# A change to a kernel

A Trainium2 kernel in Tile. Each change is traced through the code before it is run; then its result is given, and at the end why.

## The inputs

From the reference program:

~~~python
kernel_name = 'mk_decoder_preln_d4_seqx_r4_38baa7'
~~~

The reference program's inputs, by name, type and shape:

~~~text
x: float32 [16, 128, 256]
ctx_768: float32 [16, 128, 192]
L0_attn_Wq: float32 [256, 256]
L0_attn_bq: float32 [256]
L0_attn_Wk: float32 [256, 256]
L0_attn_bk: float32 [256]
L0_attn_Wv: float32 [256, 256]
L0_attn_bv: float32 [256]
L0_attn_Wo: float32 [256, 256]
L0_attn_bo: float32 [256]
L0_xattn_Wq: float32 [256, 256]
L0_xattn_bq: float32 [256]
L0_xattn_Wk: float32 [192, 256]
L0_xattn_bk: float32 [256]
L0_xattn_Wv: float32 [192, 256]
L0_xattn_bv: float32 [256]
L0_xattn_Wo: float32 [256, 256]
L0_xattn_bo: float32 [256]
L0_xattn_ln_gamma: float32 [256]
L0_xattn_ln_beta: float32 [256]
L0_ffn_Wr: float32 [256, 32]
L0_ffn_br: float32 [32]
L0_ffn_Wg_s: float32 [256, 128]
L0_ffn_bg_s: float32 [128]
L0_ffn_Wu_s: float32 [256, 128]
L0_ffn_bu_s: float32 [128]
L0_ffn_Wd_s: float32 [128, 256]
L0_ffn_bd_s: float32 [256]
L0_ffn_Wg: float32 [32, 256, 128]
L0_ffn_bg: float32 [32, 128]
L0_ffn_Wu: float32 [32, 256, 128]
L0_ffn_bu: float32 [32, 128]
L0_ffn_Wd: float32 [32, 128, 256]
L0_ffn_bd: float32 [32, 256]
L1_attn_W_q: float32 [256, 256]
L1_attn_W_k: float32 [256, 256]
L1_attn_W_v: float32 [256, 256]
L1_attn_W_o: float32 [256, 256]
L1_attn_centers: float32 [16, 64, 16]
L1_attn_log_scales: float32 [16, 64]
L1_attn_amplitudes: float32 [16, 64]
L1_xattn_Wq: float32 [256, 1024]
L1_xattn_Wk: float32 [192, 1024]
L1_xattn_Wv: float32 [192, 1024]
L1_xattn_Wo: float32 [1024, 256]
L1_xattn_bo: float32 [256]
L1_ffn_w_gate: float32 [1024, 256]
L1_ffn_w_up: float32 [1024, 256]
L1_ffn_w_down: float32 [256, 1024]
L2_attn_norm_w: float32 [256]
L2_attn_out_w_blk: float32 [256, 512]
L2_attn_out_b_blk: float32 [256]
L2_attn_f_in_w: float32 [1288, 256]
L2_attn_f_conv_w: float32 [768, 4]
L2_attn_f_conv_b: float32 [768]
L2_attn_f_dt_bias: float32 [8]
L2_attn_f_A_log: float32 [8]
L2_attn_f_D: float32 [8]
L2_attn_f_gnorm_w: float32 [512]
L2_attn_f_out_w: float32 [256, 512]
L2_attn_b_in_w: float32 [1288, 256]
L2_attn_b_conv_w: float32 [768, 4]
L2_attn_b_conv_b: float32 [768]
L2_attn_b_dt_bias: float32 [8]
L2_attn_b_A_log: float32 [8]
L2_attn_b_D: float32 [8]
L2_attn_b_gnorm_w: float32 [512]
L2_attn_b_out_w: float32 [256, 512]
L2_xattn_Wq: float32 [256, 512]
L2_xattn_Wk: float32 [192, 512]
L2_xattn_Wv: float32 [192, 512]
L2_xattn_Wout: float32 [512, 256]
L2_xattn_bout: float32 [256]
L2_ffn_Wg: float32 [256, 8]
L2_ffn_W1: float32 [8, 256, 512]
L2_ffn_W2: float32 [8, 512, 256]
L3_attn_proj_w: float32 [256, 256]
L3_attn_proj_b: float32 [256]
L3_attn_wq: float32 [16, 16, 16]
L3_attn_wk: float32 [16, 16, 16]
L3_xattn_Wq: float32 [256, 512]
L3_xattn_Wk: float32 [192, 512]
L3_xattn_Wv: float32 [192, 512]
L3_xattn_Wo: float32 [512, 256]
L3_xattn_bo: float32 [256]
L3_ffn_W_fc: float32 [1024, 256]
L3_ffn_b_fc: float32 [1024]
L3_ffn_A_fc: float32 [16, 256]
L3_ffn_B_fc: float32 [1024, 16]
L3_ffn_W_proj: float32 [256, 1024]
L3_ffn_b_proj: float32 [256]
L3_ffn_A_proj: float32 [16, 1024]
L3_ffn_B_proj: float32 [256, 16]
~~~

## The kernel

This version passes the check below. Parts that the changes do not touch are left out, as marked.

~~~python
from contextlib import ExitStack
import concourse.bass as bass
import concourse.tile as tile
from concourse import bass_isa, mybir
from concourse.masks import make_identity
from concourse._compat import with_exitstack
F = mybir.dt.float32
BF = mybir.dt.bfloat16
U32 = mybir.dt.uint32
AF = mybir.ActivationFunctionType
ALU = mybir.AluOpType
AX = mybir.AxisListType
PSUM = bass.MemoryType.PSUM
P = 128
B = 16
T = B * P
DM = 256
DC = 192
NG = 4
GB = B // NG
GT = GB * P
EPS = 1e-5
MAGIC = 12582912.0
NEG = -1.0e30
class Decoder:
    def __init__(self, ctx, tc, a, out):
        self.tc, self.nc, self.a, self.out = tc, tc.nc, a, out
        nc = self.nc
        pool = lambda name, bufs, **k: ctx.enter_context(tc.tile_pool(name=name, bufs=bufs, **k))
        self.const = pool("const", 1)
        self.wp = pool("weights", 1)
        self.hp = pool("hidden", 1)
        self.sm = pool("small", 4)
        self.open_psum()
        self.flip = 0
        const = self.const
        self.x = []
        xv = a["x"].rearrange("(g b s) d -> g s b d", b=GB, s=P)
        for g in range(NG):
            xt = const.tile([P, GB, DM], F, tag=f"x{g}", name=f"x{g}")
            nc.sync.dma_start(out=xt, in_=xv[g])
            self.x.append(xt)
        self.col = const.tile([P, a["cols"].shape[1]], F, tag="cols", name="cols")
        nc.sync.dma_start(out=self.col, in_=a["cols"])
        self.ident = const.tile([P, P], F, tag="ident", name="ident")
        make_identity(nc, self.ident)
        self.identb = const.tile([P, P], BF, tag="identb", name="identb")
        nc.vector.tensor_copy(self.identb, self.ident)
        self.ones = const.tile([P, P], F, tag="ones", name="ones")
        nc.gpsimd.memset(self.ones, 1.0)
        self.eps = const.tile([P, 1], F, tag="eps", name="eps")
        nc.gpsimd.memset(self.eps, EPS)
        self.tri = {}
        for name, step, mult in (("up", 1, -1), ("low", -1, 1)):
            t = const.tile([P, P], F, tag=f"tri_{name}", name=f"tri_{name}")
            nc.gpsimd.affine_select(
                out=t, in_=self.ones, pattern=[[step, P]], compare_op=ALU.is_ge, fill=0.0, base=0, channel_multiplier=mult
            )
            self.tri[name] = t
        self.hmask = const.tile([P, 8], F, tag="hmask", name="hmask")
        nc.gpsimd.affine_select(
            out=self.hmask, in_=self.ones[:, 0:8], pattern=[[-16, 8]], compare_op=ALU.is_ge, fill=0.0, base=0, channel_multiplier=1
        )
        nc.gpsimd.affine_select(
            out=self.hmask, in_=self.hmask, pattern=[[16, 8]], compare_op=ALU.is_ge, fill=0.0, base=15, channel_multiplier=-1
        )
        self.par = const.tile([P, 2], F, tag="par", name="par")
        nc.vector.tensor_reduce(self.par, self.hmask.rearrange("p (h two) -> p two h", two=2), AX.X, ALU.add)
        self.bc = const.tile([P, a["bcast"].shape[1]], F, tag="bcast", name="bcast")
        nc.sync.dma_start(out=self.bc, in_=a["bcast"].to_broadcast([P, a["bcast"].shape[1]]))
        self.ctx0 = const.tile([P, T], F, tag="ctx0", name="ctx0")
        self.ctx1 = const.tile([DC - P, T], F, tag="ctx1", name="ctx1")
    def open_psum(self):
        self.psum = ExitStack()
        self.ps = self.psum.enter_context(self.tc.tile_pool(name="psum", bufs=1, space=PSUM))
    def close_psum(self):
        self.psum.close()
    def b1(self, name="b1"):
        return self.ps.tile([P, 512], F, tag="b1", name=name, bufs=4)
    def b2(self, name="b2"):
        return self.ps.tile([P, 1024], F, tag="b2", name=name, bufs=2)
    def small(self, shape, name, dt=F, bufs=None):
        return self.sm.tile(shape, dt, tag=f"{name}_{'x'.join(map(str, shape))}", name=name, bufs=bufs)
    def evac(self, out, in_):
        self.flip ^= 1
        if self.flip:
            self.nc.vector.tensor_copy(out, in_)
        else:
            self.nc.scalar.copy(out, in_)
    def slot(self, shape, name):
        return self.wp.tile(shape, F, tag="w8", name=name, bufs=7)
    def load_into(self, dst, key):
        src = self.a[key]
        rows = src.shape[0]
        full = rows // P
        self.nc.sync.dma_start(out=dst[:, 0:full, :], in_=src[0 : full * P, :].rearrange("(c p) n -> p c n", p=P))
        if rows % P:
            self.nc.sync.dma_start(out=dst[0 : rows % P, full, :], in_=src[full * P : rows, :])
    def load(self, key, chunks=None):
        rows, n = self.a[key].shape
        w = self.slot([P, -(-rows // P), n], key)
        self.load_into(w, key)
        return w
    def load4(self, keys):
        w = self.slot([P, len(keys), 2, DM], keys[0])
        for i, key in enumerate(keys):
            self.load_into(w[:, i], key)
        return [w[:, i] for i in range(len(keys))]
    def row(self, key):
        r = self.wp.tile([1, DM], F, tag="row", name=key, bufs=6)
        self.nc.sync.dma_start(out=r, in_=self.a[key])
        return r
    def brow(self, wk, key):
        r = wk.tile([P, DM], F, tag=key, name=key)
        self.nc.sync.dma_start(out=r, in_=self.a[key].to_broadcast([P, DM]))
        return r
    def c(self, name):
        lo, n = COLS[name]
        return self.col[:, lo : lo + n]
    def b(self, name):
        lo, n = BCAST[name]
        return self.bc[:, lo : lo + n]
    def mm(self, out, pairs, bias=None):
        n = len(pairs)
        for i, (lhsT, rhs) in enumerate(pairs):
            self.nc.tensor.matmul(out, lhsT, rhs, start=i == 0, stop=i == n - 1 and bias is None)
        if bias is not None:
            self.nc.tensor.matmul(out, self.ones[0:1, 0 : out.shape[0]], bias, start=False, stop=True)
    def ctx_l(self, w, lo, hi, cols):
        return [(w[:, 0, lo:hi], self.ctx0[:, cols]), (w[0 : DC - P, 1, lo:hi], self.ctx1[:, cols])]
    def ctx_r(self, w, lo, hi, cols):
        return [(self.ctx0[:, cols], w[:, 0, lo:hi]), (self.ctx1[:, cols], w[0 : DC - P, 1, lo:hi])]
    def transpose_group(self, src, dst, width=DM, shift=None):
        for k in range(width // P):
            ps = self.b1("tr")
            for t in range(GB):
                self.nc.tensor.transpose(ps[:, t * P : (t + 1) * P], src[:, t, k * P : (k + 1) * P], self.ident)
            if shift is None:
                self.evac(dst[:, k, :], ps)
            else:
                self.nc.vector.tensor_scalar(dst[:, k, :], ps, shift, None, ALU.add)
    def rsqrt(self, out, in_, scale=1.0):
        self.nc.scalar.activation(out, in_, AF.Sqrt, bias=self.eps[:, 0:1], scale=scale)
        self.nc.vector.reciprocal(out, out)
    def norm_tokens(self, src, dst, engine=None):
        nc = self.nc
        st = self.small([P, GB, 6], "bnst")
        mv = self.small([P, GB, 2], "bnmv")
        rs = self.small([P, GB], "rstd")
        for t in range(GB):
            nc.vector.bn_stats(st[:, t, :], src[:, t, :])
            nc.vector.bn_aggr(mv[:, t, :], st[:, t, :])
        self.rsqrt(rs, mv[:, :, 1])
        for t in range(GB):
            (engine or nc.vector).tensor_scalar(
                dst[:, t, :], src[:, t, :], mv[:, t, 0:1], rs[:, t : t + 1], ALU.subtract, ALU.mult
            )
    def layernorm(self, g, engine=None):
        h = self.hp.tile([P, GB, DM], F, tag="h", name="h", bufs=2)
        self.norm_tokens(self.x[g], h, engine)
        return h
    def hidden_T(self, h, shift=None):
        hT = self.hp.tile([P, 2, GT], F, tag="hT", name="hT", bufs=5)
        self.transpose_group(h, hT, shift=shift)
        return hT
    def add_x(self, g, t, ps):
        self.nc.vector.tensor_tensor(self.x[g][:, t, :], self.x[g][:, t, :], ps, ALU.add)
    def project_out(self, wk, c, wo, bias, done):
        nch = c.shape[1] // P
        cT = wk.tile([P, nch, P], F, tag="cT", name="cT", bufs=2)
        for k0 in range(0, nch, 4):
            k1 = min(nch, k0 + 4)
            ps = self.b1("ctr")
            for k in range(k0, k1):
                self.nc.tensor.transpose(ps[:, (k - k0) * P : (k - k0 + 1) * P], c[:, k * P : (k + 1) * P], self.ident)
            self.evac(cT[:, k0:k1, :].rearrange("p c n -> p (c n)"), ps[:, 0 : (k1 - k0) * P])
        po = self.b1("proj")[:, 0:DM]
        self.mm(po, [(cT[:, k, :], wo[:, k, :]) for k in range(nch)], bias)
        done(po)
    def values16(self, wk, pairs_of, bias):
        nc = self.nc
        v = wk.tile([P, GB, 16, 17], F, tag="v16", name="v16", bufs=2)
        nc.gpsimd.memset(v[:, :, :, 16:17], 1.0)
        for t in range(GB):
            ps = self.b1("v")[:, 0:DM]
            self.mm(ps, pairs_of(t), bias)
            self.evac(v[:, t, :, 0:16], ps.rearrange("p (h d) -> p h d", h=16))
        return v
    def values32(self, wk, pairs, bias):
        nc = self.nc
        v = wk.tile([P, 16, 32], F, tag="v32", name="v32", bufs=6)
        nc.gpsimd.memset(v[:, :, 16:32], 0.0)
        nc.gpsimd.memset(v[:, :, 16:17], 1.0)
        ps = self.b1("v")[:, 0:DM]
        self.mm(ps, pairs)
        nc.vector.tensor_tensor(
            v[:, :, 0:16], ps.rearrange("p (h d) -> p h d", h=16), bias.rearrange("p (h d) -> p h d", h=16), ALU.add
        )
        return v
    def maxima16(self, qb, kbm, s):
        nc = self.nc
        nm = self.small([P, 2, 4, 2], "nm", BF)
        tiles = [self.b1("s16") for _ in range(4)]
        for ps in tiles:
            nc.tensor.matmul(ps, self.identb, self.cmask, start=True, stop=False)
        for half in range(2):
            for r in range(4):
                rows = slice(32 * r, 32 * r + 32)
                nc.tensor.matmul(
                    tiles[r][:, 256 * half : 256 * half + 256].rearrange("p (a k) -> p a k", a=2),
                    qb[rows, half, s],
                    kbm[rows, half, :, s],
                    start=False,
                    stop=half == 1,
                )
        for r in range(4):
            nc.vector.tensor_reduce(
                nm[:, :, r, :], tiles[r].rearrange("p (h a k) -> p h a k", h=2, a=2), AX.X, ALU.max, negate=True
            )
        return nm
    def exponentials16(self, wk, qm, kT, s, scale, nm):
        nc = self.nc
        tiles = [self.b2("st16").rearrange("p (r h a q) -> p r h a q", r=2, h=2, a=2) for _ in range(2)]
        for half in range(2):
            for r in range(4):
                rows = slice(32 * r, 32 * r + 32)
                nc.tensor.matmul(
                    tiles[r // 2][:, r % 2, half],
                    kT[rows, half, s],
                    qm[rows, half, :, s],
                    start=half == 0,
                    stop=half == 1 and nm is None,
                )
        if nm is not None:
            for r in range(4):
                for half in range(2):
                    for i in range(2):
                        nc.tensor.matmul(
                            tiles[r // 2][:, r % 2, half, i],
                            nm[:, half, r, i : i + 1].to_broadcast([P, P]),
                            self.identb,
                            start=False,
                            stop=half == 1 and i == 1,
                        )
        es = []
        for i, st in enumerate(tiles):
            e = wk.tile([P, 2, 2, 2, P], F, tag=f"e16{i}", name=f"e16{i}", bufs=2)
            nc.scalar.activation(
                e.rearrange("p r h a q -> p (r h a q)"), st.rearrange("p r h a q -> p (r h a q)"), AF.Exp, scale=scale
            )
            if nm is not None:
                flat = e.rearrange("p r h a q -> p (r h a) q")
                nc.gpsimd.affine_select(
                    out=flat, in_=flat, pattern=[[0, 8], [1, P]], compare_op=ALU.is_ge, fill=0.0, base=0, channel_multiplier=-1
                )
            es.append(e)
        return es
    def combine16(self, wk, es, v, wo, done):
        nc = self.nc
        ps = self.b1("o16")
        for k, (half, i) in enumerate(((0, 0), (1, 0), (0, 1), (1, 1))):
            n = 2 * half + i
            for j in range(4):
                nc.tensor.matmul(
                    ps[32 * j : 32 * j + 32, n * P : (n + 1) * P],
                    v[:, 4 * n + j, :],
                    es[i][:, j // 2, half, j % 2, :],
                    start=k == 0,
                    stop=k == 3,
                )
        o = wk.tile([P, 512], F, tag="oT", name="oT", bufs=2)
        nc.scalar.copy(o, ps)
        ps = self.b1("o16t")
        for n in range(4):
            nc.tensor.transpose(ps[:, n * P : (n + 1) * P], o[:, n * P : (n + 1) * P], self.ident)
        po = ps.rearrange("p (h d) -> p h d", h=16)
        c = wk.tile([P, DM], F, tag="c", name="c", bufs=2)
        r = self.small([P, 16], "rsum")
        nc.vector.reciprocal(r, po[:, :, 16])
        nc.vector.tensor_tensor(
            c.rearrange("p (h d) -> p h d", h=16), po[:, :, 0:16], r.unsqueeze(2).to_broadcast([P, 16, 16]), ALU.mult
        )
        self.project_out(wk, c, wo, None, done)
    def staggered(self, prologue, maxima, exponentials, combine):
        state = {0: prologue(0)}
        nm = maxima(state[0], 0, 0) if maxima else None
        last = None
        for n in range(B):
            g, t = divmod(n, GB)
            es = exponentials(state[g], g, t, nm)
            if t == GB - 2 and g + 1 < NG:
                state[g + 1] = prologue(g + 1)
            if maxima and n + 1 < B:
                nm = maxima(state[(n + 1) // GB], (n + 1) // GB, (n + 1) % GB)
            if last is not None:
                combine(*last)
            last = state[g], g, t, es
        combine(*last)
    def normalize(self, c, po, heads, d, eps=None):
        nc = self.nc
        r = self.small([P, heads], "rsum")
        if eps is None:
            nc.vector.reciprocal(r, po[:, :, d])
        else:
            nc.vector.tensor_scalar(r, po[:, :, d], eps, None, ALU.add)
            nc.vector.reciprocal(r, r)
        nc.vector.tensor_tensor(
            c.rearrange("p (h d) -> p h d", h=heads), po[:, :, 0:d], r.unsqueeze(2).to_broadcast([P, heads, d]), ALU.mult
        )
    def l0_attn(self):
        nc = self.nc
        wq, wk_, wv, wo = self.load4(["L0_attn_Wq", "L0_attn_Wk", "L0_attn_Wv", "L0_attn_Wo"])
        self.nc.sync.dma_start(out=self.ctx0, in_=self.a["ctxT"][0:P, :])
        self.nc.sync.dma_start(out=self.ctx1, in_=self.a["ctxT"][P:DC, :])
        with self.tc.tile_pool(name="l0a", bufs=1) as wk:
            bv, bo = self.brow(wk, "L0_attn_bv"), self.brow(wk, "L0_attn_bo")
            cm = wk.tile([P, 4, P], BF, tag="cmask", name="cmask")
            nc.gpsimd.memset(cm, 0.0)
            nc.gpsimd.affine_select(
                out=cm, in_=cm, pattern=[[0, 4], [-1, P]], compare_op=ALU.is_ge, fill=NEG, base=0, channel_multiplier=1
            )
            self.cmask = cm.rearrange("p h k -> p (h k)")
            bqm = wk.tile([P, 2, 2], F, tag="bqm", name="bqm")
            nc.vector.tensor_tensor(
                bqm,
                self.c("L0_attn_bq").unsqueeze(2).to_broadcast([P, 2, 2]),
                self.par.unsqueeze(1).to_broadcast([P, 2, 2]),
                ALU.mult,
            )
            bk = self.c("L0_attn_bk")
            T4 = lambda t: slice(t * P, (t + 1) * P)
            def prologue(g):
                hT = self.hidden_T(self.layernorm(g))
                nc.gpsimd.tensor_tensor(self.x[g], self.x[g], bo.unsqueeze(1).to_broadcast([P, GB, DM]), ALU.add)
                qm = wk.tile([P, 2, 2, GT], F, tag="qm", name="qm", bufs=2)
                qb = wk.tile([P, 2, GT], BF, tag="qb", name="qb", bufs=2)
                kT = wk.tile([P, 2, GT], F, tag="kT", name="kT", bufs=2)
                kbm = wk.tile([P, 2, 2, GT], BF, tag="kbm", name="kbm", bufs=1)
                for half in range(2):
                    cols = slice(half * P, (half + 1) * P)
                    ps = self.b1("qT")
                    self.mm(ps, [(wq[:, k, cols], hT[:, k, :]) for k in range(2)])
                    nc.vector.tensor_scalar(
                        qm[:, half, 0, :], ps, self.c("L0_attn_bq")[:, half : half + 1], self.par[:, 0:1], ALU.add, ALU.mult
                    )
                    nc.scalar.activation(
                        qm[:, half, 1, :], ps, AF.Identity, scale=self.par[:, 1:2], bias=bqm[:, half, 1:2]
                    )
                    nc.gpsimd.tensor_tensor(qb[:, half, :], qm[:, half, 0, :], qm[:, half, 1, :], ALU.add)
                    ps = self.b1("kT")
                    self.mm(ps, [(wk_[:, k, cols], hT[:, k, :]) for k in range(2)])
                    nc.vector.tensor_scalar(kT[:, half, :], ps, bk[:, half : half + 1], None, ALU.add)
                    for i in range(2):
                        nc.gpsimd.tensor_scalar(kbm[:, half, i, :], kT[:, half, :], self.par[:, i : i + 1], None, ALU.mult)
                v = [self.values32(wk, [(hT[:, k, T4(t)], wv[:, k, :]) for k in range(2)], bv) for t in range(GB)]
                return qm, qb, kT, kbm, v
            self.staggered(
                prologue,
                lambda s, g, t: self.maxima16(s[1], s[3], T4(t)),
                lambda s, g, t, nm: self.exponentials16(wk, s[0], s[2], T4(t), 0.25, nm),
                lambda s, g, t, es: self.combine16(wk, es, s[4][t], wo, lambda ps: self.add_x(g, t, ps)),
            )
    def l0_xattn(self):
        nc = self.nc
        wq, wk_, wv, wo = self.load4(["L0_xattn_Wq", "L0_xattn_Wk", "L0_xattn_Wv", "L0_xattn_Wo"])
        gamma, beta = self.b("ln_gamma"), self.b("ln_beta")
        T4 = lambda t: slice(t * P, (t + 1) * P)
        def over_length(n, scale):
            nc.vector.tensor_scalar(n, n, 1e-24, None, ALU.max)
            nc.scalar.activation(n, n, AF.Sqrt, scale=scale)
            nc.vector.reciprocal(n, n)
        with self.tc.tile_pool(name="l0x", bufs=1) as wk:
            bq, bv, bo = (self.brow(wk, f"L0_xattn_{n}") for n in ("bq", "bv", "bo"))
            def prologue(g):
                kT = wk.tile([P, 2, GT], F, tag="kT", name="kT", bufs=2)
                sq = self.hp.tile([P, 2, GT], F, tag="hT", name="ksq", bufs=5)
                for half in range(2):
                    ps = self.b1("kT")
                    self.mm(ps, self.ctx_l(wk_, half * P, (half + 1) * P, slice(g * GT, (g + 1) * GT)))
                    nc.vector.tensor_scalar(kT[:, half, :], ps, self.c("L0_xattn_bk")[:, half : half + 1], None, ALU.add)
                    nc.scalar.activation(sq[:, half, :], kT[:, half, :], AF.Square)
                ps = self.b1("ksum")[:, 0:GB]
                for t in range(GB):
                    self.mm(ps[:, t : t + 1], [(sq[:, half, T4(t)], self.ones[:, 0:1]) for half in range(2)])
                rk = self.small([P, GB], "rk")
                nc.vector.tensor_copy(rk, ps)
                over_length(rk, 16.0)
                v = [
                    self.values32(wk, self.ctx_r(wv, 0, DM, slice(g * GT + t * P, g * GT + (t + 1) * P)), bv)
                    for t in range(GB)
                ]
                hT = self.hidden_T(self.layernorm(g))
                qp = wk.tile([P, GB, DM], F, tag="qp", name="qp", bufs=2)
                n = self.small([P, GB], "l2n")
                junk = wk.tile([P, DM], BF, tag="junk", name="junk", bufs=1)
                for t in range(GB):
                    ps = self.b1("qp")[:, 0:DM]
                    self.mm(ps, [(hT[:, k, T4(t)], wq[:, k, :]) for k in range(2)])
                    nc.vector.tensor_tensor(qp[:, t, :], ps, bq, ALU.add)
                    nc.scalar.activation(junk, qp[:, t, :], AF.Square, accum_out=n[:, t : t + 1])
                over_length(n, 1.0)
                u = self.hp.tile([P, GB, DM], F, tag="h", name="unit", bufs=2)
                for t in range(GB):
                    nc.gpsimd.tensor_scalar(u[:, t, :], qp[:, t, :], n[:, t : t + 1], None, ALU.mult)
                qm = wk.tile([P, 2, 2, GT], F, tag="qm", name="qm", bufs=2)
                for half in range(2):
                    ps = self.b1("utr")
                    for t in range(GB):
                        nc.tensor.transpose(ps[:, T4(t)], u[:, t, half * P : (half + 1) * P], self.ident)
                    nc.vector.tensor_scalar(qm[:, half, 0, :], ps, self.par[:, 0:1], None, ALU.mult)
                    nc.scalar.activation(qm[:, half, 1, :], ps, AF.Copy, scale=self.par[:, 1:2])
                nc.gpsimd.tensor_tensor(qp, qp, bo.unsqueeze(1).to_broadcast([P, GB, DM]), ALU.add)
                return qm, kT, rk, v, qp
            def combine(s, g, t, es):
                qp = s[4]
                self.combine16(
                    wk, es, s[3][t], wo, lambda ps: nc.vector.tensor_tensor(qp[:, t, :], qp[:, t, :], ps, ALU.add)
                )
                if t == GB - 1:
                    self.norm_tokens(qp, qp)
                    nc.gpsimd.tensor_tensor(qp, qp, gamma.unsqueeze(1).to_broadcast([P, GB, DM]), ALU.mult)
                    nc.gpsimd.tensor_tensor(qp, qp, beta.unsqueeze(1).to_broadcast([P, GB, DM]), ALU.add)
                    nc.gpsimd.tensor_tensor(self.x[g], self.x[g], qp, ALU.add)
            self.staggered(
                prologue,
                None,
                lambda s, g, t, nm: self.exponentials16(wk, s[0], s[1], T4(t), s[2][:, t : t + 1], None),
                combine,
            )
    def l0_ffn(self):
        nc = self.nc
        E, K = 32, 8
        wr = self.wp.tile([P, 2, E], F, tag="wr", name="wr")
        self.load_into(wr, "L0_ffn_Wr")
        bd = self.wp.tile([E, DM], F, tag="bd", name="bd")
        nc.sync.dma_start(out=bd, in_=self.a["L0_ffn_bd"])
        bds = self.row("L0_ffn_bd_s")
        def expert(e):
            w = self.slot([P, 3, DM], "expert")
            a = self.a
            gu = [a["L0_ffn_Wg_s"], a["L0_ffn_Wu_s"]] if e < 0 else [a["L0_ffn_Wg"][e], a["L0_ffn_Wu"][e]]
            for i, src in enumerate(gu):
                nc.sync.dma_start(
                    out=w[:, i, :].rearrange("p (c n) -> p c n", c=2), in_=src.rearrange("(c p) n -> p c n", p=P)
                )
            nc.sync.dma_start(out=w[:, 2, :], in_=a["L0_ffn_Wd_s"] if e < 0 else a["L0_ffn_Wd"][e])
            return w
        with self.tc.tile_pool(name="l0f", bufs=1) as wk:
            hTs = []
            w_all = wk.tile([P, B * E + P], F, tag="w_all", name="w_all")
            nc.gpsimd.memset(w_all[:, B * E :], 0.0)
            for g in range(NG):
                hT = self.hidden_T(self.layernorm(g))
                hTs.append(hT)
# ... lines 455 to 457 left out
                aff = wk.tile([P, GB, E], F, tag="aff", name="aff", bufs=2)
# ... lines 459 to 463 left out
                rest = wk.tile([P, GB, E], F, tag="rest", name="rest", bufs=2)
# ... lines 465 to 479 left out
            for g in range(NG):
                ps = self.b1("wT")
                for t in range(GB):
                    o = (g * GB + t) * E
                    nc.tensor.transpose(ps[:, t * P : (t + 1) * P], w_all[:, o : o + P], self.ident)
                wT = wk.tile([E, GT], F, tag="wT", name="wT", bufs=2)
                self.evac(wT, ps[0:E, :])
# ... lines 487 to 490 left out
            for e in range(-1, E):
# ... lines 492 to 494 left out
                for g in range(NG):
# ... lines 496 to 498 left out
                    gs = wk.tile([P, GT], F, tag="gs", name="gs", bufs=3)
# ... lines 500 to 511 left out
    def l1_attn(self):
# ... lines 513 to 519 left out
        with self.tc.tile_pool(name="l1a", bufs=1) as wk:
            c2row = wk.tile([1, 2, 512], F, tag="c2row", name="c2row")
            nc2 = wk.tile([P, 8], F, tag="nc2", name="nc2")
            am = wk.tile([P, 8, 2], F, tag="am", name="am")
            with self.tc.tile_pool(name="l1prep", bufs=1) as pp:
# ... lines 525 to 529 left out
                c2 = pp.tile([P, 1024], F, tag="c2", name="c2")
# ... lines 531 to 550 left out
            for g in range(NG):
                hT = self.hidden_T(self.layernorm(g))
                qk, sq = [], []
                for name, w in (("qT", wq), ("kT", wk_)):
                    dst = wk.tile([P, 2, GT], F, tag=name, name=name)
                    d2 = wk.tile([P, 2, GT], F, tag=f"{name}2", name=f"{name}2")
# ... lines 557 to 564 left out
                qa = wk.tile([P, 8, GT], F, tag="qa", name="qa")
# ... lines 566 to 571 left out
                for t in range(GB):
# ... lines 573 to 580 left out
                    ka = wk.tile([P, 1024], F, tag="ka", name="ka", bufs=2)
# ... lines 582 to 589 left out
                    va = wk.tile([P, 272], F, tag="va", name="va", bufs=2)
# ... lines 591 to 599 left out
                    c = wk.tile([P, DM], F, tag="c", name="c", bufs=2)
                    self.normalize(c, po.rearrange("p (h d) -> p h d", h=16), 16, 16, eps=1e-6)
                    self.project_out(wk, c, wo, None, lambda ps: self.add_x(g, t, ps))
    def xattn64(self, H, names, bias, tag):
        nc = self.nc
        NC = H // 2
        wq, wk_, wv, wo = (self.load(n) for n in names)
        bo = self.row(bias)
        with self.tc.tile_pool(name=tag, bufs=1) as wk:
            for g in range(NG):
                gs = slice(g * GT, (g + 1) * GT)
                kT = wk.tile([P, NC, GT], F, tag="kT", name="kT")
# ... lines 612 to 616 left out
                qT = wk.tile([P, NC, GT], F, tag="qT", name="qT")
# ... lines 618 to 621 left out
                for t in range(GB):
                    s = slice(t * P, (t + 1) * P)
                    v = wk.tile([P, H, 65], F, tag="v64", name="v64", bufs=2)
# ... lines 625 to 629 left out
                    c = wk.tile([P, H * 64], F, tag="c", name="c", bufs=2)
# ... lines 631 to 633 left out
    def attend64(self, wk, qT, kT, v, s, n, c):
# ... lines 635 to 638 left out
        for j, i in heads:
            nc.tensor.matmul(sc[:, j, i, :], qT[r(j), 4 * n + i, s], kT[r(j), 4 * n + i, s], start=i == 0, stop=i == 3)
        nm = self.small([P, 2, 4], "nm64", BF)
        nc.vector.tensor_reduce(nm, sc, AX.X, ALU.max, negate=True)
        st = self.b2("st64").rearrange("p (j i q) -> p j i q", j=2, i=4)
        for j, i in heads:
            nc.tensor.matmul(st[:, j, i, :], kT[r(j), 4 * n + i, s], qT[r(j), 4 * n + i, s], start=i == 0, stop=False)
        for j, i in heads:
            nc.tensor.matmul(
                st[:, j, i, :], nm[:, j, i : i + 1].to_broadcast([P, P]), self.identb, start=False, stop=i == 3
            )
        e = wk.tile([P, 2, 4, P], F, tag="e64", name="e64", bufs=2)
        nc.scalar.activation(e, st, AF.Exp, scale=0.125)
        po = self.b2("o64").rearrange("p (a x) -> p a x", a=2)[:, :, 0:260].rearrange("p a (h d) -> p a h d", h=4)
        for h in range(8):
            nc.tensor.matmul(po[:, h // 4, h % 4, :], e[:, h % 2, h // 2, :], v[:, 8 * n + h, :], start=True, stop=True)
        for a in range(2):
            o = (8 * n + 4 * a) * 64
            self.normalize(c[:, o : o + 256], po[:, a], 4, 64)
    def l1_xattn(self):
        self.xattn64(16, [f"L1_xattn_{n}" for n in ("Wq", "Wk", "Wv", "Wo")], "L1_xattn_bo", "l1x")
    def quantized(self, src, out, unit, engine):
        nc = self.nc
        nt = src.shape[1]
        nc.vector.tensor_reduce(unit, src, AX.X, ALU.max, apply_absolute_value=True)
        nc.vector.tensor_scalar(unit, unit, 1e-5, 1.0 / 127.0, ALU.max, ALU.mult)
        q = self.small([P, nt], "qscale")
        nc.vector.reciprocal(q, unit)
        for t in range(nt):
            engine.tensor_scalar(out[:, t, :], src[:, t, :], q[:, t : t + 1], MAGIC, ALU.mult, ALU.add)
    def l1_ffn(self):
        nc = self.nc
        ws = [self.load(f"L1_ffn_{n}") for n in ("w_gate", "w_up", "w_down")]
        with self.tc.tile_pool(name="l1f", bufs=1) as wk:
            mean = wk.tile([P, 3], F, tag="mean", name="mean")
            part = wk.tile([P, 3], F, tag="part", name="part")
            wsc = wk.tile([P, 3], F, tag="wsc", name="wsc")
            shift = wk.tile([P, 1], F, tag="shift", name="shift")
            nc.gpsimd.memset(shift, -MAGIC)
            for i, w in enumerate(ws):
                flat = w.rearrange("p c n -> p (c n)")
                p16 = self.small([P, 16], "p16")
                nc.vector.tensor_reduce(
                    p16, flat.rearrange("p (a n) -> p a n", a=16), AX.X, ALU.add, apply_absolute_value=True
                )
                nc.vector.tensor_reduce(part[:, i : i + 1], p16, AX.X, ALU.add)
# ... lines 685 to 689 left out
            for i, w in enumerate(ws):
# ... lines 691 to 693 left out
                t = wk.tile(list(w.shape), BF, tag=f"wb{i}", name=f"wb{i}")
# ... lines 695 to 697 left out
            for g in range(NG):
# ... lines 699 to 701 left out
                hT = wk.tile([P, 2, GT], BF, tag="hTb", name="hTb", bufs=2)
# ... lines 703 to 706 left out
                for t in range(GB):
                    y = wk.tile([P, 1, 1024], F, tag="gy", name="gy", bufs=3)
                    for n in range(2):
# ... lines 710 to 716 left out
                        up = wk.tile([P, 512], F, tag="up", name="up", bufs=2)
# ... lines 718 to 722 left out
                    yT = wk.tile([P, 8, P], BF, tag="yT", name="yT", bufs=2)
                    for n in range(2):
                        ps = self.b1("ytr")
                        for k in range(4):
                            o = (4 * n + k) * P
                            nc.tensor.transpose(ps[:, k * P : (k + 1) * P], y[:, 0, o : o + P], self.ident)
                        nc.scalar.activation(
                            yT[:, 4 * n : 4 * n + 4, :].rearrange("p c n -> p (c n)"), ps, AF.Identity, bias=shift
# ... lines 731 to 735 left out
    def l2_attn(self):
        nc = self.nc
        CH, NH = 768, 8
# ... lines 739 to 748 left out
        with self.tc.tile_pool(name="l2a", bufs=1) as wk:
# ... lines 750 to 753 left out
            pw = wk.tile([P, 2, 4, DM], F, tag="pw", name="pw")
# ... lines 755 to 759 left out
            na = wk.tile([P, 2, NH], F, tag="na", name="na")
# ... lines 761 to 764 left out
            for d, t in (("f", "low"), ("b", "up")):
                after[d] = wk.tile([P, P], F, tag=f"after_{d}", name=f"after_{d}")
                nc.vector.tensor_tensor(after[d], self.tri[t], self.ident, ALU.subtract)
            for g in range(NG):
# ... lines 769 to 771 left out
                junk = wk.tile([P, DM], F, tag="junk", name="junk", bufs=2)
# ... lines 773 to 785 left out
                dt = wk.tile([P, 2, GB, NH], F, tag="dt", name="dt", bufs=2)
                da = wk.tile([P, 2, GB, NH], F, tag="da", name="da", bufs=2)
# ... lines 788 to 814 left out
    def mamba(self, wk, g, i, d, hT, wz, wx, dt, da, upto, after, pw, bias):
        nc = self.nc
        NH = 8
        xs = wk.tile([P, 6, GT], F, tag="xs", name="xs", bufs=1)
        cw, cbias = self.c(f"L2_{d}_conv_w"), self.c(f"L2_{d}_conv_b")
        for ch in range(6):
            ps = self.b1("xBC")
            self.mm(ps, [(wx[:, k, ch * P : (ch + 1) * P], hT[:, k, :]) for k in range(2)])
            xc = wk.tile([P, GB, P + 3], F, tag="xc", name="xc", bufs=2)
# ... lines 824 to 826 left out
            acc = wk.tile([P, GB, P], F, tag="acc", name="acc", bufs=2)
# ... lines 828 to 835 left out
        z = wk.tile([P, GB, 512], F, tag="z", name="z", bufs=1)
# ... lines 837 to 841 left out
        for t in range(GB):
# ... lines 843 to 845 left out
            cbm = wk.tile([P, P], F, tag="cbm", name="cbm", bufs=2)
            nc.vector.tensor_tensor(cbm, ps, upto, ALU.mult)
            rd = wk.tile([P, NH, P], F, tag="rd", name="rd", bufs=1)
# ... lines 849 to 856 left out
            w = wk.tile([P, NH, P], F, tag="w", name="w", bufs=2)
# ... lines 858 to 860 left out
            for c in range(4):
                nc.tensor.transpose(px[:, c * P : (c + 1) * P], xs[:, c, s], self.ident)
            xt = wk.tile([P, NH, 64], F, tag="xt", name="xt", bufs=2)
            nc.scalar.copy(xt.rearrange("p h d -> p (h d)"), px)
            xd = wk.tile([P, NH, 64], F, tag="xd", name="xd", bufs=2)
# ... lines 866 to 880 left out
    def l2_xattn(self):
        self.xattn64(8, [f"L2_xattn_{n}" for n in ("Wq", "Wk", "Wv", "Wout")], "L2_xattn_bout", "l2x")
    def l2_ffn(self):
        nc = self.nc
        E, CAP = 8, T // 8
        NB = B + E - 1
        I32 = mybir.dt.int32
        wg = self.wp.tile([P, 2, E], F, tag="wg2", name="wg2")
# ... lines 889 to 891 left out
        with self.tc.tile_pool(name="l2f", bufs=1) as wk:
            tile_ = lambda shape, name, dt=F, bufs=1: wk.tile(shape, dt, tag=name, name=name, bufs=bufs)
# ... lines 894 to 919 left out
            logits = self.b1("logits")[:, 0 : B * E]
            for g in range(NG):
                hg = h[:, g * GB : (g + 1) * GB, :]
                self.norm_tokens(self.x[g], hg)
# ... lines 924 to 963 left out
            def ranks(mask):
                nc.vector.tensor_copy(run[0][:, 8:, :], mask)
                for i, k in enumerate((1, 2, 4, 8)):
                    src, dst = run[i % 2], run[1 - i % 2]
                    nc.vector.tensor_tensor(dst[:, 8:, :], src[:, 8:, :], src[:, 8 - k : 8 + B - k, :], ALU.add)
                ps = self.b1("rank")
                self.mm(ps[:, 0 : B * E], [(upb, flat(mask)), (onesb, flat(run[0][:, 7 : 7 + B, :]))])
                self.mm(ps[:, B * E : (B + 1) * E], [(onesb, run[0][:, 7 + B, :])])
                return ps[:, 0 : B * E].rearrange("p (t e) -> p t e", e=E), ps[:, B * E : (B + 1) * E]
            above = tile_([P, B, E], "above", BF)
# ... lines 974 to 1016 left out
            at = tile_([P, B], "at", U32)
# ... lines 1018 to 1039 left out
            for b in range(NB):
                if b % 4 == 0:
                    k = min(4, NB - b)
                    hb = wk.tile([P, 4, DM], F, tag="hb", name="hb", bufs=2)
# ... lines 1044 to 1057 left out
                for k in range(2):
                    nc.tensor.transpose(ps[:, k * P : (k + 1) * P], hb[:, b % 4, k * P : (k + 1) * P], self.ident)
                hT = wk.tile([P, 2, P], F, tag="hTs", name="hTs", bufs=3)
                nc.vector.tensor_copy(hT.rearrange("p c n -> p (c n)"), ps)
                ps = self.b1("h1")
                self.mm(ps, [(hT[:, k, :], w1[:, k, :]) for k in range(2)])
                y = wk.tile([P, 512], F, tag="y", name="y", bufs=2)
                nc.scalar.activation(y, ps, AF.Gelu)
                ps = self.b1("ytr")
                for c in range(4):
                    nc.tensor.transpose(ps[:, c * P : (c + 1) * P], y[:, c * P : (c + 1) * P], self.ident)
                yT = wk.tile([P, 4, P], F, tag="yT", name="yT", bufs=2)
                nc.vector.tensor_copy(yT.rearrange("p c n -> p (c n)"), ps)
                po = self.b1("h2")[:, 0:DM]
                self.mm(po, [(yT[:, c, :], w2[:, c, :]) for c in range(4)])
                yo = wk.tile([P, DM], F, tag="yo", name="yo", bufs=2)
                nc.scalar.copy(yo, po)
                nc.scalar.dma_start(out=ys[b * P : (b + 1) * P, :], in_=yo)
            for t in range(B):
                back = wk.tile([P, DM], F, tag="back", name="back", bufs=4)
# ... lines 1078 to 1082 left out
    def l3_attn(self):
# ... lines 1084 to 1089 left out
        with self.tc.tile_pool(name="l3a", bufs=1) as wk:
            one16 = wk.tile([P, 4], F, tag="one16", name="one16")
# ... lines 1092 to 1094 left out
            slot1 = wk.tile([P, 1], F, tag="slot1", name="slot1")
            nc.vector.tensor_reduce(slot1, one16, AX.X, ALU.add)
            mts = []
            for i in range(2):
                mt = wk.tile([P, GB, P], F, tag=f"mt{i}", name=f"mt{i}")
                nc.gpsimd.memset(mt, 0.0)
                mts.append(mt)
            v = wk.tile([P, B, 16, 32], F, tag="v", name="v")
            nc.gpsimd.memset(v[:, :, :, 16:32], 0.0)
            nc.gpsimd.memset(v[:, :, :, 16:17], 1.0)
            pT = [self.slot([P, T], "pT") for _ in range(2)]
            for g in range(NG):
                hT = self.hidden_T(self.layernorm(g))
                for half in range(2):
# ... lines 1109 to 1118 left out
            with self.tc.tile_pool(name="l3ps", bufs=1, space=PSUM) as pp:
                self.l3_units(wk, pp, wqk, pT, v, slot1, mts)
            self.open_psum()
    def l3_units(self, wk, pp, wqk, pT, v, slot1, mts):
        nc = self.nc
        r = lambda j: slice(32 * j, 32 * j + 32)
        one = lambda name: pp.tile([P, 512], F, tag="one", name=name, bufs=3)
        heads = {}
        def pinned(*a, **k):
            self.tc.keep_in_program_order(nc.tensor.matmul(*a, **k))
        def project(hg):
            half, o = hg // 2, (hg % 2) * P
            qT, kT = (self.slot([P, T], n) for n in ("qT", "kT"))
            qb, kb = (self.hp.tile([P, T], BF, tag="hT", name=n, bufs=5) for n in ("qb", "kb"))
            heads[hg] = qT, kT, qb, kb
            for g in range(NG):
                gs = slice(g * GT, (g + 1) * GT)
                ps = [one(n) for n in ("q", "k")]
# ... lines 1137 to 1142 left out
        def shift(u):
            hg, g = divmod(u, NG)
            qT, mt = heads[hg][0], mts[u % 2]
            ps = one("mT")
            for t in range(GB):
                nc.tensor.transpose(ps[:, t * P : (t + 1) * P], mt[:, t, :], self.ident)
            gs = slice(g * GT, (g + 1) * GT)
            nc.vector.tensor_tensor(qT[:, gs], qT[:, gs], ps, ALU.add)
        def maxima():
            for u in range(16):
                hg, g = divmod(u, NG)
                if g == 0:
                    project(hg)
                qT, kT, qb, kb = heads[hg]
                for t in range(GB):
                    mx = self.small([P, 4, 4], "mx")
                    for c in range(16):
                        kc, j = divmod(c, 4)
                        ps = one("smax")
                        pinned(
                            ps,
                            qb[r(j), (g * GB + t) * P : (g * GB + t + 1) * P],
                            kb[r(j), kc * 512 : (kc + 1) * 512],
                            start=True,
                            stop=True,
                        )
                        nc.vector.tensor_reduce(mx[:, kc, j : j + 1], ps, AX.X, ALU.max)
                        if c == 15:
                            nc.vector.tensor_reduce(
                                mts[u % 2][:, t, :].rearrange("p (j s) -> p j s", j=4)[:, :, 16],
                                mx.rearrange("p k j -> p j k"),
                                AX.X,
                                ALU.max,
                                negate=True,
                            )
                        if c % 2:
                            yield
                shift(u)
        def finish(u, sb):
            hg, g = divmod(u, NG)
            ps = one("out")
            for t in range(GB):
                nc.tensor.transpose(ps[:, t * P : (t + 1) * P], sb[:, t * P : (t + 1) * P], self.ident)
            o = ps.rearrange("p (t j s) -> p t j s", t=GB, j=4)
            rs = self.small([P, GB, 4], "rsum")
            nc.vector.reciprocal(rs, o[:, :, :, 16])
            c = wk.tile([P, GB, 64], F, tag="c", name="c", bufs=1)
# ... lines 1190 to 1197 left out
        before, done = None, None
        def values(u, kt, e, acc):
            for j in range(4):
                pinned(acc[r(j), :], v[:, kt, 4 * (u // NG) + j, :], e[:, j, :], start=kt == 0, stop=kt == B - 1)
            if kt == B - 1:
                sb = wk.tile([P, GT], F, tag="sb", name="sb", bufs=1)
                nc.scalar.copy(sb, acc)
                return u, sb
        for u in range(16):
            hg, g = divmod(u, NG)
            qT, kT = heads[hg][:2]
            gs = slice(g * GT, (g + 1) * GT)
            for kt in range(B):
                ks = slice(kt * P, (kt + 1) * P)
                e = wk.tile([P, 4, GT], F, tag="e", name="e", bufs=3)
                for jj in (1, 0):
                    next(mxs, None)
                    ps = pp.tile([P, 2, GT], F, tag="st", name="st", bufs=2)
                    for i in range(2):
                        j = 2 * jj + i
                        pinned(ps[:, i, :], kT[r(j), ks], qT[r(j), gs], start=True, stop=True)
                    nc.scalar.activation(e[:, 2 * jj : 2 * jj + 2, :], ps, AF.Exp, scale=1.0 / 16.0)
                if done is not None:
# ... lines 1221 to 1226 left out
                if acc is None:
                    acc = pp.tile([P, GT], F, tag="acc", name="acc", bufs=1)
                before = u, kt, e, acc
        finish(*values(*before))
    def l3_xattn(self):
        self.xattn64(8, [f"L3_xattn_{n}" for n in ("Wq", "Wk", "Wv", "Wo")], "L3_xattn_bo", "l3x")
    def l3_ffn(self):
# ... lines 1234 to 1237 left out
        with self.tc.tile_pool(name="l3f", bufs=1) as wk:
            lora = {}
            for n, shape in (("A_fc", DM), ("BT_fc", 1024), ("A_proj", 1024), ("BT_proj", DM)):
                lora[n] = wk.tile([16, shape], F, tag=n, name=n)
                nc.sync.dma_start(out=lora[n], in_=self.a[f"L3_{n}"])
            mx = wk.tile([P, 2], F, tag="mx", name="mx")
            for i, w in enumerate(ws):
                nc.vector.tensor_reduce(
                    mx[:, i : i + 1], w.rearrange("p c n -> p (c n)"), AX.X, ALU.max, apply_absolute_value=True
                )
            sc = wk.tile([P, 2], F, tag="sc", name="sc")
            inv = wk.tile([P, 2], F, tag="inv", name="inv")
# ... lines 1250 to 1266 left out
            for g in range(NG):
                hT = self.hidden_T(self.layernorm(g))
                y = wk.tile([P, 8, GT], F, tag="y", name="y", bufs=2)
# ... lines 1270 to 1278 left out
LAYERS = [
# ... lines 1280 to 1282 left out
def kernel_body(ctx: ExitStack, tc: tile.TileContext, a: dict, out: bass.AP):
    d = Decoder(ctx, tc, a, out)
    for name in LAYERS:
        getattr(d, name)()
    d.close_psum()
COLS = {}
BCAST = {}
# ... lines 1290 to 1368 left out
def kernel(**inputs):
    import concourse.bacc as _bacc
    from concourse.bass_utils import run_bass_kernel_spmd as _run
    nc = _bacc.Bacc("TRN2", target_bir_lowering=False, num_devices=1)
    arrays, aps = {}, {}
    for name, v in _layout(inputs).items():
        arrays[f"in_{name}_dram"] = v
        aps[name] = nc.dram_tensor(f"in_{name}_dram", v.shape, mybir.dt.from_np(v.dtype), kind="ExternalInput").ap()
    out = nc.dram_tensor("out_0_dram", (T, DM), F, kind="ExternalOutput").ap()
# ... lines 1378 to 1382 left out
~~~

## The check

Each version is built for the chip and then run in the instruction-level simulator with its race detector on. The run must end, and the outputs must be finite and agree with the reference within bounds. A version can fail by a data race, a semaphore race, a deadlock, NaN or inf, wrong values, a read of memory that it has not written, or a refusal by the build. The simulator fills memory that was never written with NaN and refuses most reads of bytes that still belong to an earlier tile. Tile gives a tile its slot at its first write; tiles of one tag take their slots in the order in which the code first writes them, while other ready work may be reordered; a deadlock over slots is found when the kernel is built.

## Change 1, to the kernel above

~~~diff
--- before.py
+++ after.py
@@ -186,6 +186,8 @@
             self.mm(ps, pairs_of(t), bias)
             self.evac(v[:, t, :, 0:16], ps.rearrange("p (h d) -> p h d", h=16))
         return v
+    def pinned(self, *a, **k):
+        self.tc.keep_in_program_order(self.nc.tensor.matmul(*a, **k))
     def values32(self, wk, pairs, bias):
         nc = self.nc
         v = wk.tile([P, 16, 32], F, tag="v32", name="v32", bufs=6)
@@ -202,11 +204,11 @@
         nm = self.small([P, 2, 4, 2], "nm", BF)
         tiles = [self.b1("s16") for _ in range(4)]
         for ps in tiles:
-            nc.tensor.matmul(ps, self.identb, self.cmask, start=True, stop=False)
+            self.pinned(ps, self.identb, self.cmask, start=True, stop=False)
         for half in range(2):
             for r in range(4):
                 rows = slice(32 * r, 32 * r + 32)
-                nc.tensor.matmul(
+                self.pinned(
                     tiles[r][:, 256 * half : 256 * half + 256].rearrange("p (a k) -> p a k", a=2),
                     qb[rows, half, s],
                     kbm[rows, half, :, s],
@@ -224,7 +226,7 @@
         for half in range(2):
             for r in range(4):
                 rows = slice(32 * r, 32 * r + 32)
-                nc.tensor.matmul(
+                self.pinned(
                     tiles[r // 2][:, r % 2, half],
                     kT[rows, half, s],
                     qm[rows, half, :, s],
@@ -235,7 +237,7 @@
             for r in range(4):
                 for half in range(2):
                     for i in range(2):
-                        nc.tensor.matmul(
+                        self.pinned(
                             tiles[r // 2][:, r % 2, half, i],
                             nm[:, half, r, i : i + 1].to_broadcast([P, P]),
                             self.identb,
@@ -261,7 +263,7 @@
         for k, (half, i) in enumerate(((0, 0), (1, 0), (0, 1), (1, 1))):
             n = 2 * half + i
             for j in range(4):
-                nc.tensor.matmul(
+                self.pinned(
                     ps[32 * j : 32 * j + 32, n * P : (n + 1) * P],
                     v[:, 4 * n + j, :],
                     es[i][:, j // 2, half, j % 2, :],
~~~

### Trace

1. The hunks in order.
 - Hunk 1 adds `Decoder.pinned`, which wraps each `nc.tensor.matmul` in `tc.keep_in_program_order`.
 - Hunk 2, `maxima16`: the four `cmask` matmuls and eight `qb`/`kbm` matmuls become pinned. They write four PSUM tiles of tag `b1` (bufs 4).
 - Hunk 3, `exponentials16`: eight `kT`/`qm` matmuls into two `b2` tiles (bufs 2).
 - Hunk 4, same method: sixteen `nm` matmuls into the same tiles.
 - Hunk 5, `combine16`: sixteen matmuls into one `b1` tile `o16`.
 No shape, index, flag or operand changes.

2. Does the new name resolve? `self.pinned(...)` is a method defined on `Decoder`. `l3_units` has a local `pinned` of the same form, called without `self`, so the two do not clash. Operands are unchanged, so engine and memory legality is unchanged.

3. What order is now fixed? `staggered` writes, for each n: `exponentials(n)`, possibly `prologue(g + 1)`, `maxima(n+1)`, `combine(n-1)`. In written order the pinned matmuls are therefore exp(0), max(1), exp(1), max(2), comb(0), exp(2), max(3), comb(1), and so on, after max(0); comb(1) stands directly behind max(3). The prologue's own matmuls go through `mm` and stay free, as do the transposes.

4. First trips, n=0 and n=1 in `l0_attn`. `prologue(0)` makes four `v32` tiles (bufs 6), called v0 to v3, leaving two slots free. The four `s16` tiles of max(0) fit once the prologue's `b1` tiles have been evacuated. exp(0) fills both `b2` slots, and exp(1) follows after the Exp activations read them. `e16` has two slots: es(0) and es(1). comb(0) runs after max(2) and releases v0 and es(0). Nothing blocks here.

5. Trip n=2, where `t == GB - 2`. exp(2) takes the `e16` slot of es(0), already combined. `prologue(1)` then makes v4 to v7. v4 and v5 take the two free slots and v6 takes v0's slot. v7 needs v1's slot. v1 is read by comb(1), which is written later in this same trip, after max(3). Can v7 still get its slot? Only if comb(1) can run before v7 is needed.

6. Which PSUM tile waits with v7? In `values32`, v7's first write is `nc.gpsimd.memset(v[:, :, 16:32], 0.0)`, which waits for a slot. `ps = self.b1("v")[:, 0:DM]` is filled by `self.mm(ps, pairs)`, which needs only `hT` and `wv`. Its only reader is the `tensor_tensor` writing `v[:, :, 0:16]`. So that PSUM tile holds one of the four `b1` slots until v7 has storage, hence until comb(1) has finished with v1.

7. Now max(3). Its `s16` tiles follow that PSUM tile in tag `b1`, so they come after it. One slot is held, so at most three are available: tiles 0, 1 and 2 take them by `self.pinned(ps, self.identb, self.cmask, ...)`. Tile 3's first write is the fourth `cmask` matmul, which needs a slot. Before the change, tile 0 could receive its two `qb`/`kbm` matmuls, be reduced by `tensor_reduce` and be freed for tile 3. Pinned, the `qb`/`kbm` matmuls of tile 0 stand after the fourth `cmask` matmul.

8. Who can free a slot? Tiles 0 to 2 need matmuls behind the blocked one. The held `v` tile needs v7, which needs v1, which needs comb(1); comb(1) is pinned behind all of max(3). Its `o16` tile also follows the `s16` tiles in tag `b1`. The cycle is: fourth `cmask` matmul → `v` PSUM slot → v7 slot → comb(1) → fourth `cmask` matmul. No free transpose or evacuation breaks it.

9. Does `kbm` with `bufs=1` add another cycle? `kbm` of group 1 waits for max(3), the last reader of group 0's. Its writes read SBUF `kT`, already evacuated from PSUM, so no `b1` slot is held by it. It does not relieve step 8 either.

10. `l0_xattn` has no maxima: `s16` tiles are absent, so comb(1)'s single `o16` can use one of three remaining `b1` slots while v7 waits. exp(2) needs only `b2`. That layer closes.

11. Could pinning expose a race or wrong sums? Start flags keep their written order, so accumulation in each bank is as written. That suspicion closes.

12. The left-out lines of `l3_units` and others do not bear on this. The slot cycle at n=2 of `l0_attn` needs no particular timing, and a deadlock over slots is found when the kernel is built. The forecast is a deadlock, met before any value is computed.

Verdict before the run: it deadlocks (chance of passing: 5 in 100).

### Result

The version deadlocked.

~~~text
DeadlockException: Deadlock detected!
Tile expert_4070 (needed by I-4071, InstDMACopy from kernel.py::445) is waiting for a slot of tag 'w8' of pool 'weights' (bufs=7); all of that tag's slots are held by L0_attn_Wq_104, L0_xattn_Wq_1918, expert_3702, expert_3766, expert_3842, expert_3918, expert_3994.
Tile L3_ffn_b_proj_24860 (needed by I-24861, InstDMACopy from kernel.py::111) is waiting for a slot of tag 'row' of pool 'weights' (bufs=6); all of that tag's slots are held by L0_ffn_bd_s_3363, L1_xattn_bo_7419, L2_attn_out_b_blk_10822, L2_xattn_bout_13498, L3_attn_proj_b_16285, L3_xattn_bo_23534.
Tile v32_490 (needed by I-491, InstMemset from kernel.py::194) is waiting for a slot of tag 'v32' (without tag= or offset=, a tile's tag is its name) of pool 'l0a' (bufs=6); all of that tag's slots are held by v32_192, v32_199, v32_206, v32_469, v32_476, v32_483.
Tile kbm_444 (needed by I-455, InstTensorScalarPtr from kernel.py::356) is waiting for a slot of tag 'kbm' (without tag= or offset=, a tile's tag is its name) of pool 'l0a' (bufs=1); all of that tag's slots are held by kbm_160.
Tile s16_501 (needed by I-505, InstMatmult from kernel.py::190) is waiting for a slot of tag 'b1' of pool 'psum' (bufs=4); all of that tag's slots are held by s16_498, s16_499, s16_500, v_493.
If the tiles on a line above must be live at the same time, raise bufs= for their tag or give some of them another tag.
  line 1380, in kernel: with tile.TileContext(nc) as tc:
~~~

## Trying a fix

Step 8 found it: s16_501, written by I-505, waits behind v_493, v32_490 and the pinned comb(1), while s16_498 to s16_500 lack their `qb`/`kbm` matmuls. Completing each `s16` tile before the next begins frees slots within max(3), keeps every pin and needs no more storage.

~~~diff
--- before.py
+++ after.py
@@ -204,9 +204,8 @@
         nm = self.small([P, 2, 4, 2], "nm", BF)
         tiles = [self.b1("s16") for _ in range(4)]
-        for ps in tiles:
-            self.pinned(ps, self.identb, self.cmask, start=True, stop=False)
-        for half in range(2):
-            for r in range(4):
-                rows = slice(32 * r, 32 * r + 32)
+        for r in range(4):
+            rows = slice(32 * r, 32 * r + 32)
+            self.pinned(tiles[r], self.identb, self.cmask, start=True, stop=False)
+            for half in range(2):
                 self.pinned(
                     tiles[r][:, 256 * half : 256 * half + 256].rearrange("p (a k) -> p a k", a=2),
~~~

With one `b1` slot held, tile 0 receives all three matmuls, is reduced and yields its slot to tile 3. Then max(3) ends, comb(1) releases v1, and v7 and `kbm` follow. Each bank keeps its order of `cmask`, half 0, half 1 and its flags, so the sums stay. No storage is added. The remaining risk is a second slot cycle in the pinned chain; the two `b2` tiles and the single `o16` show none. Chance of passing: 91 in 100.

The patched version passed the check.

The pass confirms that finishing each `s16` tile before the next opens the slot cycle, with every pin and both `bufs` counts kept; it was not run on a chip. The patch cures the fault. It gives up the written interleaving of the four row groups, whose matmuls now come tile by tile in the pinned chain. `bufs=6` for `v32` is the other count in the cycle: seven slots would hold v1 to v3 and v4 to v7 together, but at 2 KiB more per partition, which the other tiles and pools of this kernel do not leave free; no run tested that.

## Why change 1 failed

The rule comes from the code's `keep_in_program_order` together with the stated slot order: a pinned first write that waits for a slot also holds back the pinned matmuls written directly behind it, with no unpinned matmul or transpose between, those that would free the slot included. The version before the change had the same prologue placement. There, unpinned `qb`/`kbm` matmuls could complete and free an early `s16` tile before the fourth `cmask` matmul.

On a chip. The build stops while the instructions are being ordered, so no program exists and nothing reaches a chip.

The trace in hindsight. Steps 7 and 8 decided it and hold; the message confirms their count. Step 9's doubt about `kbm` is settled as far as the waiting tile goes: it does wait for group 0's, as the step says.

Step 10 is thin. It counts one `o16`, but `combine16` with `project_out` also takes `o16t`, `ctr` and `proj`, and the prologue's later `b1` tiles come first. Its conclusion is borne out: the patched version keeps both the pins and the prologue order in `l0_xattn`, and passed.

Step 11 on sums was not tested by the failing build. The patched version keeps the pins and each bank's order of flags, and its outputs agreed with the reference. Step 12 names the left-out lines and rests nothing on them.

To carry over. When matmuls that fill several PSUM tiles are pinned to program order, check at each trip whether a tile's first write can wait for a slot whose release sits behind that same pinned chain, including slots held by tiles waiting on a second pool tag.
